# A change to a kernel

A Trainium2 kernel in raw Bass. Each change is traced through the code before it is run; then its result is given, and at the end why.

## The inputs

From the reference program:

~~~python
kernel_name = 'mk_cond_resid_d1_seqx_r4_d7d879'
_drawn_inputs = setup_inputs
def setup_inputs(seed: int=0):
    np.random.seed(seed)
    _w = jnp.asarray
    def _rec_inputs():
        import jax
        import jax.numpy as jnp
        _rk = jax.random.key(seed)
        x = -0.0005207 + 1.001 * jax.random.normal(jax.random.fold_in(_rk, 1), (16, 256, 256), jnp.float32)
        _lenS = 256 - jax.random.randint(jax.random.fold_in(_rk, 7), (16,), 0, max(1, 256 // 4) + 1, jnp.int32)
        _lenS2 = 256 - jax.random.randint(jax.random.fold_in(_rk, 8), (16,), 0, max(1, 256 // 4) + 1, jnp.int32)
        fside_Bx8_0 = jax.random.uniform(jax.random.fold_in(_rk, 11), (16, 8), jnp.float32, 0.0, 0.556406)
        condB_sharedgateprob = jax.random.uniform(jax.random.fold_in(_rk, 12), (16,), jnp.float32, 0.0, 0.794948)
        return (x, fside_Bx8_0, condB_sharedgateprob)
    x, fside_Bx8_0, condB_sharedgateprob = _rec_inputs()
    def _L0_cond_setup():
        import jax, jax.numpy as jnp
        import numpy as np
        E, B, S, D, F = (8, 2, 256, 256, 1024)
        key = jax.random.key(seed)
        ks = jax.random.split(key, 9)
        sc_d = 1.0 / np.sqrt(D)
        sc_f = 1.0 / np.sqrt(F)
        hidden_states = jax.random.normal(ks[0], (B, S, D), dtype=jnp.float32)
        gating_probs = jax.nn.softmax(jax.random.normal(ks[1], (B, E), dtype=jnp.float32), axis=-1)
        shared_gate_prob = jax.nn.sigmoid(jax.random.normal(ks[2], (B, 1), dtype=jnp.float32))
        Wg = jax.random.normal(ks[3], (E, D, F), dtype=jnp.float32) * sc_d
        Wu = jax.random.normal(ks[4], (E, D, F), dtype=jnp.float32) * sc_d
        Wd = jax.random.normal(ks[5], (E, F, D), dtype=jnp.float32) * sc_f
        Sg = jax.random.normal(ks[6], (D, F), dtype=jnp.float32) * sc_d
        Su = jax.random.normal(ks[7], (D, F), dtype=jnp.float32) * sc_d
        Sd = jax.random.normal(ks[8], (F, D), dtype=jnp.float32) * sc_f
        return {'hidden_states': hidden_states, 'gating_probs': gating_probs, 'shared_gate_prob': shared_gate_prob, 'Wg': Wg, 'Wu': Wu, 'Wd': Wd, 'Sg': Sg, 'Su': Su, 'Sd': Sd}
    _L0_cond_all = _L0_cond_setup()
    _L0_cond_in = {k: v for k, v in _L0_cond_all.items() if k in ('Wg', 'Wu', 'Wd', 'Sg', 'Su', 'Sd')}
    del _L0_cond_all
    return {'x': x, 'fside_Bx8_0': fside_Bx8_0, 'condB_sharedgateprob': condB_sharedgateprob, 'L0_cond_Wg': _L0_cond_in['Wg'], 'L0_cond_Wu': _L0_cond_in['Wu'], 'L0_cond_Wd': _L0_cond_in['Wd'], 'L0_cond_Sg': _L0_cond_in['Sg'], 'L0_cond_Su': _L0_cond_in['Su'], 'L0_cond_Sd': _L0_cond_in['Sd']}
def setup_inputs(seed=0):
    import zlib
    import numpy as np
    out = dict(_drawn_inputs(seed))
    spreads = {}
    factors = {}
    for name, (base, spread) in spreads.items():
        noise = np.random.default_rng([zlib.crc32(name.encode()), seed]).standard_normal(out[name].shape)
        drawn = base * np.exp(spread * noise) if base else spread * noise
        out[name] = jnp.asarray(drawn.astype(out[name].dtype))
    for name, factor in factors.items():
        out[name] = (out[name] * factor).astype(out[name].dtype)
    return out
~~~

## The kernel

This version passes the check below. Parts that the changes do not touch are left out, as marked.

~~~python
from contextlib import ExitStack
import concourse.bass as bass
from concourse import mybir
F32 = mybir.dt.float32
F32R = mybir.dt.float32r
ALU = mybir.AluOpType
ACT = mybir.ActivationFunctionType
P = 128
TOKENS = 512
P = 128
TOKENS = 512
SLOTS = 4
AHEAD = 2
D0, D1, A11, A12, S3, A22, S1, S2, S4 = range(9)
A21 = S3
FORMS = 9
RAW_BLOCKS = 4
GATE_FORMS = 7
DA11, DA12, DA22, DS1, DS2, DS3, DS4 = range(7)
B11, T1, B21, T2, B22, T3, T4 = range(7)
X_FORMS = 7
X_SUM_AT = {2: T1, 4: T2, 6: T3, 8: T4}
X_HI_AT = {6: B11, 8: T1, 10: B21, 12: T2, 14: B22, 16: T3, 18: T4}
X_LO_AT = {10: B11, 12: T1, 14: B21, 16: T2, 18: B22, 20: T3, 22: T4}
X_EXPERTS = 3
U3_EXPERT = 3
OPENING_EXPERTS = 4
OPENING_DELAY = 8
HI_IN_UNIT = {7: 9}
HI_BEHIND_UNIT = {1: 3, 2: 4, 3: 5, 4: 6, 5: 7, 6: 8}
DOWN_HI_IN_UNIT = {2: 0, 5: 2, 6: 3, 7: 4}
DOWN_HI_BEHIND_UNIT = {3: 1}
FIRST_X = (B11, B21, B22, T1, T2, T3, T4)
PLAIN = 1
ZERO_MATMULS = 8
SUM_OF = {T1: 0, T2: 1, T3: 2, T4: 3}
H_AT = {B11: 0, T1: 2, B22: 4, B21: 6, T2: 8, T3: 10, T4: 12}
def moe_kernel(nc, xT, w, probs, shared_gate, out):
    TILES, _, DC, _ = xT.shape
    EXPERTS, CHUNKS, _, W_COLS = w.shape
    BATCH, ROUTED = probs.shape
    HALVES = BATCH // TILES
    SEQ = TOKENS // HALVES
    GROUPS = TILES // 2
    PER = EXPERTS * CHUNKS
    PAIRS = CHUNKS // 2
    PER_PAIRS = EXPERTS * PAIRS
    LAST = GROUPS * PER - 1
    LAST_PAIR = (GROUPS - 1) * PER_PAIRS - 1
    BLOCK_COLS = RAW_BLOCKS * P
    G_COLS = GATE_FORMS * P
    W_SLOT = FORMS * P
    assert EXPERTS == ROUTED + 1 and W_COLS == BLOCK_COLS + DC * P and DC == 2 and TILES % 2 == 0
    assert CHUNKS == 8 and SLOTS == 4 and HALVES * TILES == BATCH
    kept_gate = nc.dram_tensor("kept_gate", [EXPERTS, CHUNKS, P, 2, G_COLS], F32, kind="Internal").ap()
    kept_down = nc.dram_tensor("kept_down", [EXPERTS, PAIRS, P, 2, G_COLS], F32, kind="Internal").ap()
    with ExitStack() as ctx:
        def sb(name, shape, dt=F32):
            return ctx.enter_context(nc.sbuf_tensor(name, shape, dt))
        def sem(name):
            return ctx.enter_context(nc.semaphore(name))
# ... lines 62 to 68 left out
        with ExitStack() as opening_only:
            def early(name, shape, dt=F32):
                return opening_only.enter_context(nc.sbuf_tensor(name, shape, dt))
# ... lines 72 to 87 left out
        def gate_forms(s):
            return sb(f"gate_forms{s}", [P, pair_cols], F32R)
# ... lines 90 to 116 left out
        def w_cols(t, s, first, last):
            return t[:, s, first * P : (last + 1) * P]
        def raw_of(s, first, last):
            return w_cols(w_raw, s, first, last)
        def hi_of(s, first, last):
            return w_cols(w_hi, s, first, last)
        def lo_of(s, first, last):
            return w_cols(w_lo, s, first, last)
        chain_ps = ctx.enter_context(nc.psum_tensor("chain_ps", [P, 2, TOKENS], F32))
        side_ps = ctx.enter_context(nc.psum_tensor("side_ps", [P, TOKENS], F32))
        p53_ps = ctx.enter_context(nc.psum_tensor("p53_ps", [P, TOKENS], F32))
        down_ps = ctx.enter_context(nc.psum_tensor("down_ps", [P, 2, DC, TOKENS], F32))
        q2_ps, q4_ps = down_ps[:, 0, 0, :], down_ps[:, 0, 1, :]
        q3_ps, q5_ps = down_ps[:, 1, 0, :], down_ps[:, 1, 1, :]
        x_loaded = [[sem(f"x_loaded{t}{c}") for c in range(DC)] for t in range(2)]
        pair_loaded = [sem(f"pair{g}_loaded") for g in range(1, GROUPS)]
        w_loaded = [sem(f"w_loaded{s}") for s in range(SLOTS)]
        d_loaded = [sem(f"d_loaded{s}") for s in range(SLOTS)]
        kept_stored = [sem(f"kept_stored{s}") for s in range(SLOTS)]
        sums_stored = [sem(f"sums_stored{s}") for s in range(2)]
        gate_loaded = [sem(f"gate_loaded{s}") for s in range(SLOTS)]
        down_loaded = [sem(f"down_loaded{s}") for s in range(2)]
        probs_loaded = sem("probs_loaded")
        shared_loaded = sem("shared_loaded")
        stored = sem("stored")
        w_sums = sem("w_sums")
        w_hi_done = sem("w_hi_done")
        w_lo_done = sem("w_lo_done")
        d_sums = sem("d_sums")
        d_hi_done = sem("d_hi_done")
        d_lo_done = sem("d_lo_done")
        w0_sums = sem("w0_sums")
        w0_hi_done = sem("w0_hi_done")
        w0_lo_done = sem("w0_lo_done")
        w1_hi_done = sem("w1_hi_done")
        w1_lo_done = sem("w1_lo_done")
        w1_gate_lo_done = sem("w1_gate_lo_done")
        b12_hi_done = sem("b12_hi_done")
        b12_lo_done = sem("b12_lo_done")
        x_sums = sem("x_sums")
        x_hi_done = sem("x_hi_done")
        x_lo_done = sem("x_lo_done")
        p1_done = sem("p1_done")
        p2_done = sem("p2_done")
        p3_done = sem("p3_done")
        p4_done = sem("p4_done")
        p5_done = sem("p5_done")
        p6_done = sem("p6_done")
        p7_done = sem("p7_done")
        down_done = [sem(f"down{t}_done") for t in range(2)]
        older_half_done = sem("older_half_done")
        last_half_done = [sem(f"last_half{t}_done") for t in range(2)]
        q_done = {q: sem(f"q{q}_done") for q in range(1, 8)}
        p1_tapped = sem("p1_tapped")
        p5_tapped = sem("p5_tapped")
        u2_tapped = sem("u2_tapped")
        p1_seeded = sem("p1_seeded")
        silu_done = [sem(f"silu{t}_done") for t in range(2)]
        h_hi_done = [sem(f"h{t}_hi_done") for t in range(2)]
        form_hi = [sem(f"form{f}_hi") for f in range(X_FORMS)]
        form_lo = [sem(f"form{f}_lo") for f in range(X_FORMS)]
        h_summed = {f: sem(f"h_sum{f}") for f in (T1, T2, T3, T4)}
# ... lines 179 to 184 left out
        h_lo_done = [sem(f"h{t}_lo_done") for t in range(2)]
# ... lines 186 to 196 left out
        def after(engine, signal, count):
            if not isinstance(count, int) or count > 0:
                engine.wait_ge(signal, count)
        def group(g, e, k):
            return g * PER + e * CHUNKS + k
        def pair(g, e, j):
            return (g - 1) * PER_PAIRS + e * PAIRS + j
        def pair_before(g, e, j):
            if j > 0:
                return g, e, j - 1
            if isinstance(e, int) and e == 0:
                return g - 1, EXPERTS - 1, PAIRS - 1
            return g, e - 1, PAIRS - 1
        def is_last(g, e, j):
            return g == GROUPS - 1 and isinstance(e, int) and e == EXPERTS - 1 and j == PAIRS - 1
        def half_cols(half):
            return slice(half * TOKENS // 2, (half + 1) * TOKENS // 2)
        def is_first(e, j):
            return isinstance(e, int) and e == 0 and j == 0
        USE = 4 * 16
        SUMS_ALL = 2 * 16 * PER_PAIRS // 2
        def kept_all(s):
            return USE * PER // SLOTS + (2 * 16 if s == (CHUNKS - 2) % SLOTS else 0)
        @block.sync
        def _(sp):
            def of(a, e, k):
                if isinstance(e, int):
                    return a[e, k]
                return a[bass.ds(e, 1), k].rearrange("a p c -> (a p) c")
            def kept_of(a, e, k, part, first, last):
                c = slice(first * P, (last + 1) * P)
                if isinstance(e, int):
                    return a[e, k, :, part, c]
                return a[bass.ds(e, 1), k, :, part, c].rearrange("a p c -> (a p) c")
            def both_of(a, e, k):
                if isinstance(e, int):
                    return a[e, k].rearrange("p h c -> p (h c)")
                return a[bass.ds(e, 1), k].rearrange("a p h c -> (a p) (h c)")
            def load_blocks(e, k):
                s = k % SLOTS
                sp.dma_start(raw_of(s, A11, A22), of(w, e, k)[:, 0:BLOCK_COLS]).then_inc(w_loaded[s], 16)
            def load_down(e, k):
                s = k % SLOTS
                sp.dma_start(raw_of(s, D0, D1), of(w, e, k)[:, BLOCK_COLS:]).then_inc(d_loaded[s], 16)
            def load_x(t, c):
                sp.dma_start(acc[:, t, c, :], xT[t, :, c, :]).then_inc(x_loaded[t][c], 16)
            def keep_gate(e, k):
                s = k % SLOTS
                for part, forms in enumerate((w_hi, w_lo)):
                    sp.dma_start(kept_of(kept_gate, e, k, part, 0, GATE_FORMS - 1), w_cols(forms, s, A11, S4).bitcast(F32)).then_inc(
                        kept_stored[s], 16
                    )
            def keep_down(e, k):
                s, j = k % SLOTS, k // 2
                first, last = (DA11, DA11) if k % 2 == 0 else (DA12, DA22)
                for part, forms in enumerate((w_hi, w_lo)):
                    sp.dma_start(
                        kept_of(kept_down, e, j, part, first, last), w_cols(forms, s, D0, D0 + last - first).bitcast(F32)
                    ).then_inc(kept_stored[s], 16)
            def keep_sums(e, j):
                for part, sums in enumerate((d_hi, d_lo)):
                    sp.dma_start(kept_of(kept_down, e, j, part, DS1, DS4), sums[:, j % 2].bitcast(F32)).then_inc(
                        sums_stored[j % 2], 16
                    )
            def load_pair_tile(t):
                sp.dma_start(acc[:, t], xT[t]).then_inc(pair_loaded[t // 2 - 1], 16)
            def first_keeps():
                sp.wait_ge(w_lo_done, 1)
                sp.wait_ge(w1_gate_lo_done, 1)
                load_blocks(0, 5)
                sp.wait_ge(w0_lo_done, 3)
                keep_down(0, 0)
                sp.wait_ge(w_lo_done, 2)
                load_blocks(0, 6)
                sp.wait_ge(w0_lo_done, 4)
                load_blocks(0, 4)
                keep_gate(0, 0)
                sp.wait_ge(w1_lo_done, 1)
                sp.wait_ge(d_sums, 4)
                load_down(0, 4)
                load_down(0, 5)
                keep_gate(0, 1)
                keep_down(0, 1)
                sp.wait_ge(w_lo_done, 3)
                load_blocks(0, 7)
                keep_gate(0, 2)
                keep_down(0, 2)
                sp.wait_ge(d_lo_done, 1)
                keep_sums(0, 0)
                sp.wait_ge(d_sums, 8)
                load_down(0, 6)
                load_down(0, 7)
# ... lines 289 to 292 left out
            def keep(e, k):
                n = group(0, e, k)
                s, j = k % SLOTS, k // 2
                if isinstance(n, int) and n in (4, 6):
                    sp.wait_ge(d_sums, 4 * (j + 1))
                if k % 2 == 1:
                    sp.wait_ge(d_lo_done, e * PAIRS + j + 1)
                else:
                    sp.wait_ge(w_lo_done, n)
                keep_gate(e, k)
                keep_down(e, k)
                if isinstance(e, int) and e == EXPERTS - 1 and k == CHUNKS - 2:
                    for part, forms in enumerate((w_hi, w_lo)):
                        sp.dma_start(last_d21[:, part].bitcast(F32), w_cols(forms, s, D1, D1).bitcast(F32)).then_inc(
                            kept_stored[s], 16
                        )
                if k % 2 == 1:
                    keep_sums(e, j)
            def fetch_gate(e, k):
                s = k % SLOTS
                sp.dma_start(gate_slot[s][:].bitcast(F32), both_of(kept_gate, e, k)).then_inc(gate_loaded[s], 16)
            def fetch_down(e, j):
                sp.dma_start(down_slot[j % 2][:].bitcast(F32), both_of(kept_down, e, j)).then_inc(down_loaded[j % 2], 16)
            def fetch(g, e, k):
                sp.wait_ge(p4_done, group(g, e, k) - 3)
                fetch_gate(e, k)
                if k % 2 == 1:
                    sp.wait_ge(q_done[3], pair(g, e, k // 2) - 1)
                    fetch_down(e, k // 2)
            def first_fetches():
                sp.wait_ge(w_lo_done, PER - 1)
                sp.wait_ge(d_lo_done, PER_PAIRS)
                sp.wait_ge(kept_stored[0], kept_all(0))
# ... lines 326 to 338 left out
            def store(g):
                for t in range(2):
                    if g == 0:
                        sp.wait_ge(added[t], 2)
                    else:
                        sp.wait_ge(u3_added, 2 * g)
                        for number in (2, 3) if t == 0 else (4, 5):
                            sp.wait_ge(finished[number], g)
                    sp.dma_start(out[2 * g + t], acc[:, 2 * g + t]).then_inc(stored, 16)
            def store_block(t, c, signal, count, cols=slice(0, TOKENS)):
                sp.wait_ge(signal, count)
                tile = 2 * (GROUPS - 1) + t
                sp.dma_start(out[tile, :, c, cols], acc[:, tile, c, cols]).then_inc(stored, 16)
# ... lines 352 to 372 left out
            with sp.Fori(1, EXPERTS - 1) as e:
                for k in range(CHUNKS):
# ... lines 375 to 377 left out
                    source = of(w if ahead < CHUNKS else w[1:EXPERTS], e, ahead % CHUNKS)
                    sp.dma_start(raw_of(s, A11, A22), source[:, 0:BLOCK_COLS]).then_inc(w_loaded[s], 16)
                    sp.dma_start(raw_of(s, D0, D1), source[:, BLOCK_COLS:]).then_inc(d_loaded[s], 16)
            for k in range(CHUNKS):
                keep(EXPERTS - 1, k)
# ... lines 383 to 403 left out
        def _(pool):
            def subtract(dst, a, b):
                return nc.gpsimd.tensor_tensor(dst, a, b, ALU.subtract)
            def weight_sums(n, s):
                def step(dst, a, b, op):
                    nc.gpsimd.tensor_tensor(raw_of(s, dst, dst), raw_of(s, a, a), raw_of(s, b, b), op).then_inc(w_sums, 1)
                step(S1, A21, A22, ALU.add)
                step(S3, A11, A21, ALU.subtract)
                pool.wait_ge(w_sums, 4 * n - 3)
                step(S2, S1, A11, ALU.subtract)
                pool.wait_ge(w_sums, 4 * n - 1)
                step(S4, A12, S2, ALU.subtract)
            def down_sums(m, j):
                a, b = (2 * j) % SLOTS, (2 * j + 1) % SLOTS
                s1, s2, s3, s4 = (d_raw[:, j % 2, i * P : (i + 1) * P] for i in range(4))
                nc.gpsimd.tensor_tensor(s1, raw_of(a, D1, D1), raw_of(b, D1, D1), ALU.add).then_inc(d_sums, 1)
                subtract(s3, raw_of(a, D0, D0), raw_of(a, D1, D1)).then_inc(d_sums, 1)
                pool.wait_ge(d_sums, 4 * m + 1)
                subtract(s2, s1, raw_of(a, D0, D0)).then_inc(d_sums, 1)
                pool.wait_ge(d_sums, 4 * m + 3)
                subtract(s4, raw_of(b, D0, D0), s2).then_inc(d_sums, 1)
            def weight_lo(e, k):
                n, s = group(0, e, k), k % SLOTS
                pool.wait_ge(w_hi_done, 2 * n)
                if not isinstance(n, int) or n >= SLOTS:
                    pool.wait_ge(kept_stored[s], USE * (e * (CHUNKS // SLOTS) + k // SLOTS))
                subtract(lo_of(s, D0, S4), raw_of(s, D0, S4), hi_of(s, D0, S4).bitcast(F32)).then_inc(w_lo_done, 1)
            def down_lo(e, j):
                m = e * PAIRS + j
                pool.wait_ge(d_hi_done, m + 1)
                if not isinstance(m, int) or m >= 2:
                    pool.wait_ge(sums_stored[j % 2], 2 * 16 * (e * (PAIRS // 2) + j // 2))
                subtract(d_lo[:, j % 2], d_raw[:, j % 2], d_hi[:, j % 2].bitcast(F32)).then_inc(d_lo_done, 1)
            def x_source(g, form):
                if form in SUM_OF:
                    return x_sum[:, SUM_OF[form]]
                t, c = {B11: (0, 0), B21: (0, 1), B22: (1, 1)}[form]
                return acc[:, 2 * g + t, c, :]
# ... lines 442 to 455 left out
            def x_form_lo(g, form):
                pool.wait_ge(x_hi_done, X_FORMS * g + form + 1)
                subtract(x_lo[:, g % 2, form], x_source(g, form), x_hi[:, g % 2, form].bitcast(F32)).then_inc(x_lo_done, 1)
            def next_x(g, e, k, delay=0):
                at = e * CHUNKS + k - delay
                if g + 1 < GROUPS and at in X_SUM_AT:
                    x_form(g + 1, X_SUM_AT[at])
                if g + 1 < GROUPS and at in X_LO_AT:
                    x_form_lo(g + 1, X_LO_AT[at])
            def next_sums(e, k):
                n = group(0, e, k)
                s = (k + 1) % SLOTS
                if not isinstance(n, int) or n < PER - 1:
                    uses = e * (CHUNKS // SLOTS) + (k + 1) // SLOTS + 1
                    pool.wait_ge(w_loaded[s], 16 * uses)
                    weight_sums(n + 1, s)
            def pair_sums(e, k):
                n = group(0, e, k)
                uses = e * (CHUNKS // SLOTS) + k // SLOTS + 1
                pool.wait_ge(d_loaded[k % SLOTS], 16 * uses)
                pool.wait_ge(d_loaded[(k + 1) % SLOTS], 16 * uses)
                if not isinstance(n, int) or n >= 4:
                    pool.wait_ge(d_hi_done, e * PAIRS + k // 2 - 1)
                down_sums(e * PAIRS + k // 2, k // 2)
            def prepare(e, k):
                next_sums(e, k)
                if k % 2 == 0:
                    pair_sums(e, k)
                weight_lo(e, k)
                if k % 2 == 1:
                    down_lo(e, k // 2)
                if isinstance(e, int) and e < OPENING_EXPERTS:
                    next_x(0, e, k, OPENING_DELAY)
            def part_lo(s, first, last):
                return subtract(lo_of(s, first, last), raw_of(s, first, last), hi_of(s, first, last).bitcast(F32))
            def coefficients():
                pool.wait_ge(shared_loaded, 16)
                nc.gpsimd.tensor_scalar(routed_part[:], shared_sb[:], -1.0, 1.0, ALU.mult, ALU.add).then_inc(coef_steps, 1)
                nc.gpsimd.tensor_copy(coef[:, ROUTED * BATCH :], shared_sb[:]).then_inc(coef_steps, 1)
                pool.wait_ge(probs_loaded, 16)
                pool.wait_ge(coef_steps, 1)
                nc.gpsimd.tensor_tensor(
                    coef[:, 0 : ROUTED * BATCH].rearrange("p (e b) -> p e b", b=BATCH),
                    probs_sb[:].rearrange("p b e -> p e b"),
                    routed_part[:].unsqueeze(1).to_broadcast([P, ROUTED, BATCH]),
                    ALU.mult,
                ).then_inc(coef_steps, 1)
            def plain_chunk_sums():
                def step(dst, a, b, op):
                    nc.gpsimd.tensor_tensor(raw_of(0, dst, dst), raw_of(0, a, a), raw_of(0, b, b), op).then_inc(w0_sums, 1)
                pool.wait_ge(w0_lo_done, 2)
                step(S1, A21, A22, ALU.add)
                step(S3, A11, A21, ALU.subtract)
                pool.wait_ge(w0_sums, 1)
                step(S2, S1, A11, ALU.subtract)
                pool.wait_ge(w0_sums, 3)
                step(S4, A12, S2, ALU.subtract)
            def first_chunks():
                plain_chunk_sums()
                next_sums(0, 0)
                coefficients()
                pool.wait_ge(w_hi_done, 2)
                part_lo(1, S3, S4).then_inc(w_lo_done, 1)
                next_sums(0, 1)
                next_sums(0, 2)
                pool.wait_ge(w_hi_done, 3)
                part_lo(2, D0, A22)
                pool.wait_ge(w_hi_done, 4)
                part_lo(2, S1, S4).then_inc(w_lo_done, 1)
                part_lo(1, D0, D1).then_inc(w1_lo_done, 1)
                pair_sums(0, 0)
                weight_lo(0, 3)
                next_sums(0, 3)
                down_lo(0, 0)
                weight_lo(0, 4)
                pair_sums(0, 2)
                next_sums(0, 4)
                weight_lo(0, 5)
                down_lo(0, 1)
                next_sums(0, 5)
                pair_sums(0, 4)
                weight_lo(0, 6)
                next_sums(0, 6)
                down_lo(0, 2)
                pair_sums(0, 6)
                weight_lo(0, 7)
                next_sums(0, 7)
                down_lo(0, 3)
            def form_lo_of(form, q, count):
                pool.wait_ge(form_hi[form], count)
                subtract(h_forms[:, H_AT[form] + 1], h_full[form][:], h_forms[:, H_AT[form]].bitcast(F32)).then_inc(
                    form_lo[form], 1
                )
            def h_pair(g, e, j):
                n, pc = group(g, e, 2 * j), pair(g, e, j)
                static = isinstance(e, int) and e < X_EXPERTS
                started = not isinstance(pc, int) or pc > 0
                if started:
                    pool.wait_ge(h1_done, n)
                    pool.wait_ge(h_summed[T1], pc)
# ... lines 556 to 583 left out
            def add_u3(g, t):
                pool.wait_ge(tapped[7], g * PER_PAIRS)
                pool.wait_ge(finished[5 if t else 4], g)
                a = acc[:, 2 * g + t, 1, :]
                nc.gpsimd.tensor_tensor(a, u3_sum[:, g % 2], a, ALU.add).then_inc(u3_added, 1)
# ... lines 589 to 617 left out
        def _(pe):
            def product(bank, weights, moving, start, stop, goes_on=False):
                (w_high, w_low), (hi, lo) = weights, moving
                on = dict(skip_group_check=goes_on)
                nc.tensor.matmul(bank, w_high, hi, start=start, stop=False, **on)
                nc.tensor.matmul(bank, w_high, lo, start=False, stop=False, **on)
                return nc.tensor.matmul(bank, w_low, hi, start=False, stop=stop, **on)
            def made(s, form):
                return hi_of(s, form, form), lo_of(s, form, form)
            def two(slot, form):
                return slot[:, form * P : (form + 1) * P], slot[:, G_COLS + form * P : G_COLS + (form + 1) * P]
            def fetched(s, form):
                return two(gate_slot[s], form - A11)
            def x_of(g, form, first):
                if first:
                    pe.wait_ge(x_lo_done, X_FORMS * g + form + 1 if g > 0 else FIRST_X.index(form) + 1)
                return x_hi[:, g % 2, form, :], x_lo[:, g % 2, form, :]
            def p4(g, k, n, first=False):
                pe.wait_ge(up1_done, n + 1 - PLAIN)
                weights = made(k % SLOTS, A22) if g == 0 else fetched(k % SLOTS, A22)
                product(chain_ps[:, k % 2, :], weights, x_of(g, T4, first), start=False, stop=True, goes_on=True).then_inc(
                    p4_done, 1
                )
            def first_w(part):
                pe.wait_ge(w0_lo_done, part + 1)
            def down0(k, start, stop, parts=range(DC), done=None):
                for c in parts:
                    last = product(
                        down_ps[:, 0, c, :], made(k % SLOTS, D0 + c), (h0_hi[:, k % 2], h0_lo[:, k % 2]), start, stop
                    )
                last.then_inc(down_done[0] if done is None else done, 1)
            def down1(k, start, stop, parts=range(DC), done=None):
                for c in parts:
                    last = product(down_ps[:, 1, c, :], made(k % SLOTS, D0 + c), (h1_hi[:], h1_lo[:]), start, stop)
                last.then_inc(down_done[1] if done is None else done, 1)
            def p1_of(n, k):
                s = k % SLOTS
                if isinstance(n, int) and n == 1:
                    pe.wait_ge(w1_gate_lo_done, 1)
                    pe.wait_ge(silu_done[0], 1)
                else:
                    pe.wait_ge(w_lo_done, n)
                    pe.wait_ge(h_lo_done[0], n - 1)
                product(chain_ps[:, k % 2, :], made(s, A11), x_of(0, B11, False), start=True, stop=True).then_inc(p1_done, 1)
            def p5_of(n, k):
                opening = isinstance(n, int) and n == 1
                if opening:
                    pe.wait_ge(w_lo_done, 1)
                    pe.wait_ge(silu_done[1], 1)
                else:
                    pe.wait_ge(gate1_done, n - PLAIN)
                product(p53_ps[:], made(k % SLOTS, S1), x_of(0, T1, opening), start=True, stop=True).then_inc(p5_done, 1)
            def p6_of(n, k):
                pe.wait_ge(p1_tapped, n + 1 - PLAIN)
                opening = isinstance(n, int) and n == 1
                product(
                    chain_ps[:, k % 2, :], made(k % SLOTS, S2), x_of(0, T2, opening), start=False, stop=True, goes_on=True
                ).then_inc(p6_done, 1)
            def p2_of(n, k):
                pe.wait_ge(h_lo_done[1], n)
                product(side_ps[:], made(k % SLOTS, A12), x_of(0, B21, False), start=True, stop=True).then_inc(p2_done, 1)
            def p3_of(n, k):
                pe.wait_ge(p5_tapped, n + 1 - PLAIN)
                product(
                    p53_ps[:], made(k % SLOTS, S4), x_of(0, B22, False), start=False, stop=True, goes_on=True
                ).then_inc(p3_done, 1)
            def p7_of(n, k):
                pe.wait_ge(u2_tapped, n + 1 - PLAIN)
                opening = isinstance(n, int) and n == 1
                product(
                    chain_ps[:, k % 2, :], made(k % SLOTS, S3), x_of(0, T3, opening), start=False, stop=True, goes_on=True
                ).then_inc(p7_done, 1)
            def plain_chunk():
                gate0, up0, gate1, up1 = chain_ps[:, 1, :], chain_ps[:, 0, :], p53_ps[:], side_ps[:]
                a11_hi, a11_lo = made(0, A11)
# ... lines 693 to 706 left out
                product(gate1, made(0, A12), b22, start=False, stop=True).then_inc(p3_done, 1)
                product(up1, made(0, A22), b22, start=False, stop=True).then_inc(p7_done, 1)
                b21 = x_of(0, B21, True)
                product(gate0, made(0, A12), b21, start=False, stop=True).then_inc(p2_done, 1)
                product(up0, made(0, A22), b21, start=False, stop=True).then_inc(p4_done, 1)
            def first_units():
                plain_chunk()
                p1_of(1, 1)
                p5_of(1, 1)
                p6_of(1, 1)
                p3_of(1, 1)
                p2_of(1, 1)
                p7_of(1, 1)
                pe.wait_ge(h_lo_done[1], 1)
                first_w(2)
                pe.wait_ge(x_lo_done, FIRST_X.index(T4) + 1)
                down1(0, start=True, stop=False)
            def unit(e, k):
                n = group(0, e, k)
                p4(0, (k - 1) % CHUNKS, n - 1, first=isinstance(n, int) and n == 2)
                p1_of(n, k)
                p5_of(n, k)
                pe.wait_ge(h_lo_done[0], n - 1)
                down0((k - 2) % CHUNKS, start=isinstance(n, int) and n == 2, stop=False)
                p6_of(n, k)
                p2_of(n, k)
                p3_of(n, k)
                p7_of(n, k)
                pe.wait_ge(h_lo_done[1], n)
                if isinstance(n, int) and n == 2:
                    pe.wait_ge(w1_lo_done, 1)
                down1((k - 1) % CHUNKS, start=False, stop=False)
            Q_OF = {1: (DA11, B11), 2: (DA12, B21), 3: (DS4, B22), 4: (DA22, T4), 5: (DS1, T1), 6: (DS2, T2), 7: (DS3, T3)}
            OPENING_DOWN = {
# ... lines 741 to 745 left out
            SUM_BANK = {2: q2_ps, 3: q3_ps, 4: q4_ps, 5: q5_ps}
# ... lines 747 to 773 left out
                def of_form(form):
                    pe.wait_ge(form_lo[form], LAST_PAIR + 1)
                    return h_forms[:, H_AT[form]], h_forms[:, H_AT[form] + 1]
# ... lines 777 to 791 left out
            def two_groups(g, e, j):
# ... lines 793 to 797 left out
                def down_step(number):
# ... lines 799 to 801 left out
                    for tile, k, c in OPENING_DOWN.get(number, ()):
                        if k < CHUNKS - 1:
                            pe.wait_ge(h_lo_done[0], PER - CHUNKS + k + 1)
                            down0(k, start=False, stop=False, parts=(c,), done=None if c == 1 else older_half_done)
                        elif tile == 0:
                            pe.wait_ge(h_lo_done[0], PER)
                            down0(k, start=False, stop=True, parts=(c,), done=last_half_done[0] if c == 1 else None)
                        else:
                            pe.wait_ge(h_lo_done[1], PER)
                            down1(k, start=False, stop=True, parts=(c,), done=last_half_done[1] if c == 1 else None)
                def p1(n, k):
                    uses = (g - 1) * (PER // SLOTS) + e * (CHUNKS // SLOTS) + k // SLOTS + 1
                    pe.wait_ge(gate_loaded[k % SLOTS], 16 * uses)
                    if opening and k == 0:
                        pe.wait_ge(h_lo_done[0], n - 1)
                    else:
                        pe.wait_ge(silu_done[0], n)
                    product(
                        chain_ps[:, k % 2, :], fetched(k % SLOTS, A11), x_of(g, B11, first and k == 0), start=True, stop=True
                    ).then_inc(p1_done, 1)
                def p5(n, k):
                    if opening and k == 0:
                        pe.wait_ge(gate1_done, n - PLAIN)
                    else:
                        pe.wait_ge(h1_done, n)
                    product(
                        p53_ps[:], fetched(k % SLOTS, S1), x_of(g, T1, first and k == 0), start=True, stop=True
                    ).then_inc(p5_done, 1)
                def p6(n, k):
                    pe.wait_ge(p1_seeded, n - PER + 1)
                    product(
                        chain_ps[:, k % 2, :], fetched(k % SLOTS, S2), x_of(g, T2, first and k == 0), start=False, stop=True, goes_on=True
                    ).then_inc(p6_done, 1)
                def p2(k):
                    product(
                        chain_ps[:, 1 - k % 2, :], fetched(k % SLOTS, A12), x_of(g, B21, first and k == 0), start=False, stop=True, goes_on=True
                    ).then_inc(p2_done, 1)
                def p7(n, k):
                    pe.wait_ge(u4_done, n - PER + 1)
                    product(
                        chain_ps[:, k % 2, :], fetched(k % SLOTS, S3), x_of(g, T3, first and k == 0), start=False, stop=True, goes_on=True
                    ).then_inc(p7_done, 1)
                def p3(k):
                    product(
                        p53_ps[:], fetched(k % SLOTS, S4), x_of(g, B22, first and k == 0), start=False, stop=True, goes_on=True
                    ).then_inc(p3_done, 1)
# ... lines 848 to 887 left out
        def _(act):
            def weight_hi(e, k, part):
                n, s = group(0, e, k), k % SLOTS
                act.wait_ge(w_sums, 4 * n)
                act.wait_ge(d_loaded[s], 16 * (e * (CHUNKS // SLOTS) + k // SLOTS + 1))
                after(act, down_done[0], n - SLOTS + 1)
                if not isinstance(n, int) or n >= SLOTS:
                    act.wait_ge(kept_stored[s], USE * (e * (CHUNKS // SLOTS) + k // SLOTS))
                first, last = (D0, A22) if part == 0 else (S1, S4)
                nc.scalar.copy(hi_of(s, first, last), raw_of(s, first, last)).then_inc(w_hi_done, 1)
            def down_hi(e, j):
                m = e * PAIRS + j
                act.wait_ge(d_sums, 4 * (m + 1))
                if not isinstance(m, int) or m >= 2:
                    act.wait_ge(sums_stored[j % 2], 2 * 16 * (e * (PAIRS // 2) + j // 2))
                nc.scalar.copy(d_hi[:, j % 2], d_raw[:, j % 2]).then_inc(d_hi_done, 1)
            def ahead_of(e, k):
                return (e, k + AHEAD) if k + AHEAD < CHUNKS else (e + 1, k + AHEAD - CHUNKS)
# ... lines 906 to 919 left out
            def next_x(g, e, k, delay=0):
                at = e * CHUNKS + k - delay
                if g + 1 < GROUPS and isinstance(e, int) and at in X_HI_AT:
                    x_form_hi(g + 1, X_HI_AT[at])
            def h1_hi_of(n):
                act.wait_ge(h1_done, n + 1)
                after(act, down_done[1], n)
                nc.scalar.copy(h1_hi[:], side_ps[:]).then_inc(h_hi_done[1], 1)
            def h0_hi_of(n, k, full=None):
                act.wait_ge(h0_done, n + 1)
                after(act, down_done[0], n - 1)
                nc.scalar.copy(h0_hi[:, k % 2], chain_ps[:, k % 2, :] if full is None else full).then_inc(h_hi_done[0], 1)
            def tap5(n):
                act.wait_ge(p5_done, n + 1 - PLAIN)
                after(act, up1_done, n - PLAIN)
                nc.scalar.copy(tap_p5[:], p53_ps[:]).then_inc(p5_tapped, 1)
            def tap1(n, k):
                act.wait_ge(p1_done, n + 1 - PLAIN)
                after(act, gate0_done, n - PLAIN)
                nc.scalar.copy(tap_p1[:], chain_ps[:, k % 2, :]).then_inc(p1_tapped, 1)
            def tap_u2_of(n, k):
                act.wait_ge(p6_done, n + 1 - PLAIN)
                after(act, gate1_done, n - PLAIN)
                nc.scalar.copy(tap_u2[:], chain_ps[:, k % 2, :]).then_inc(u2_tapped, 1)
            def silu_of(t, n):
                act.wait_ge((gate0_done, gate1_done)[t], n + 1 - PLAIN)
                after(act, (h0_done, h1_done)[t], n)
                nc.scalar.activation(silu[:, t], gate[:, t], ACT.Silu).then_inc(silu_done[t], 1)
            def both_hi(n):
                weight_hi(n // CHUNKS, n % CHUNKS, 0)
                weight_hi(n // CHUNKS, n % CHUNKS, 1)
            def unit(e, k):
                n = group(0, e, k)
                early = isinstance(n, int) and n < CHUNKS
                if early:
                    chunk, behind = HI_IN_UNIT.get(n), HI_BEHIND_UNIT.get(n)
                    down_pair, down_behind = DOWN_HI_IN_UNIT.get(n), DOWN_HI_BEHIND_UNIT.get(n)
                    chunk = None if chunk is None else divmod(chunk, CHUNKS)
                    down_pair = None if down_pair is None else divmod(down_pair, PAIRS)
                else:
                    chunk, behind, down_behind = ahead_of(e, k), None, None
                    if isinstance(n, int) and n + AHEAD >= PER:
                        chunk = None
                    down_pair = (chunk[0], chunk[1] // 2) if chunk and k % 2 == 1 else None
                h1_hi_of(n - 1)
                tap1(n, k)
                tap5(n)
                h0_hi_of(n - 1, k - 1)
                if chunk:
                    weight_hi(*chunk, 0)
                tap_u2_of(n, k)
                if chunk:
                    weight_hi(*chunk, 1)
                if down_pair:
                    down_hi(*down_pair)
                if isinstance(e, int) and e < OPENING_EXPERTS:
                    next_x(0, e, k, OPENING_DELAY)
                silu_of(0, n)
                silu_of(1, n)
                if behind is not None:
                    both_hi(behind)
                if down_behind is not None:
                    down_hi(0, down_behind)
            def form_hi_of(form, number, ready, count, pc, full=None):
                act.wait_ge(ready, count)
                after(act, q_done[number], pc)
                nc.scalar.copy(h_forms[:, H_AT[form]], h_full[form][:] if full is None else full).then_inc(form_hi[form], 1)
            def silu1(n):
                act.wait_ge(p3_done, n + 1)
                nc.scalar.activation(p53_ps[:], p53_ps[:], ACT.Silu).then_inc(silu_done[1], 1)
# ... lines 990 to 993 left out
                def seed(n, k):
                    act.wait_ge(p1_done, n + 1 - PLAIN)
                    act.wait_ge(h0_done, n)
                    nc.scalar.copy(chain_ps[:, 1 - k % 2, :], chain_ps[:, k % 2, :]).then_inc(p1_seeded, 1)
                def silu0(n, k):
                    act.wait_ge(p2_done, n + 1)
                    act.wait_ge(h0_done, n)
                    nc.scalar.activation(silu[:, 0], chain_ps[:, 1 - k % 2, :], ACT.Silu).then_inc(silu_done[0], 1)
# ... lines 1002 to 1032 left out
            def first_w_hi(first, last):
                nc.scalar.copy(hi_of(0, first, last), raw_of(0, first, last)).then_inc(w0_hi_done, 1)
            def second_w_hi(first, last, signal):
                nc.scalar.copy(hi_of(1, first, last), raw_of(1, first, last)).then_inc(signal, 1)
            def first_units():
                x_form_hi(0, B11)
# ... lines 1039 to 1049 left out
                first_w_hi(S1, S4)
                act.wait_ge(d_loaded[0], 16)
                first_w_hi(D0, D1)
                act.wait_ge(d_loaded[1], 16)
                second_w_hi(D0, D1, w_hi_done)
                x_form_hi(0, T2)
# ... lines 1056 to 1100 left out
        def _(dve):
            def coef_of(g, e, t, half):
                c = e * BATCH + (2 * g + t) * HALVES + half
                return coef[:, c : c + 1] if isinstance(c, int) else coef[:, bass.ds(c, 1)]
            def half_of(half):
                return slice(half * SEQ, (half + 1) * SEQ)
            def weighed(dst, a, b, g, e, t, signal):
                for half in range(HALVES):
                    s = half_of(half)
                    ins = nc.vector.scalar_tensor_tensor(
                        dst[:, s], a[:, s], coef_of(g, e, t, half), b[:, s], ALU.mult, ALU.mult
                    )
                ins.then_inc(signal, 1)
            def plus(dst, a, b):
                return nc.vector.tensor_tensor(dst, a, b, ALU.add)
            def minus(dst, a, b):
                return nc.vector.tensor_tensor(dst, a, b, ALU.subtract)
            def h0(g, e, k, n, dst=None):
                dve.wait_ge(p4_done, n + 1)
                dve.wait_ge(silu_done[0], n + 1)
                bank = chain_ps[:, k % 2, :]
                weighed(bank if dst is None else dst, silu[:, 0], bank, g, e, 0, h0_done)
            def h1_made(e, n):
                dve.wait_ge(silu_done[1], n + 1)
                if isinstance(n, int) and n == 0:
                    dve.wait_ge(p7_done, 1)
                else:
                    dve.wait_ge(up1_done, n + 1 - PLAIN)
                weighed(side_ps[:], silu[:, 1], side_ps[:], 0, e, 1, h1_done)
            def h1(g, e, n, dst):
                dve.wait_ge(silu_done[1], n + 1)
                dve.wait_ge(up1_done, n + 1 - PLAIN)
                weighed(dst, silu[:, 1], p53_ps[:], g, e, 1, h1_done)
            def h0_lo_of(n, k, full=None):
                dve.wait_ge(h_hi_done[0], n + 1)
                after(dve, down_done[0], n - 1)
                full = chain_ps[:, k % 2, :] if full is None else full
                minus(h0_lo[:, k % 2], full, h0_hi[:, k % 2].bitcast(F32)).then_inc(h_lo_done[0], 1)
            def h1_lo_of(n):
                dve.wait_ge(h_hi_done[1], n + 1)
                after(dve, down_done[1], n)
                minus(h1_lo[:], side_ps[:], h1_hi[:].bitcast(F32)).then_inc(h_lo_done[1], 1)
            def gate0(n):
                dve.wait_ge(p2_done, n + 1)
                dve.wait_ge(p1_tapped, n + 1 - PLAIN)
                after(dve, silu_done[0], n)
                plus(gate[:, 0], tap_p1[:], side_ps[:]).then_inc(gate0_done, 1)
            def gate1(n):
                dve.wait_ge(p3_done, n + 1)
                dve.wait_ge(u2_tapped, n + 1 - PLAIN)
                after(dve, silu_done[1], n)
                plus(gate[:, 1], tap_u2[:], p53_ps[:]).then_inc(gate1_done, 1)
            def up1_made(n, k):
                dve.wait_ge(p7_done, n + 1)
                dve.wait_ge(p5_tapped, n + 1 - PLAIN)
                dve.wait_ge(gate0_done, n + 1 - PLAIN)
                plus(side_ps[:], tap_p5[:], chain_ps[:, k % 2, :]).then_inc(up1_done, 1)
            def add(t, c):
                if c == 1:
                    dve.wait_ge(last_half_done[t], 1)
                else:
                    dve.wait_ge(down_done[t], PER)
                a = acc[:, t, c, :]
                plus(a, down_ps[:, t, c, :], a).then_inc(added[t], 1)
            def unit(e, k):
                n = group(0, e, k)
                h1_lo_of(n - 1)
                h0(0, e if k > 0 else e - 1, (k - 1) % CHUNKS, n - 1)
                h0_lo_of(n - 1, k - 1)
                gate0(n)
                gate1(n)
                up1_made(n, k)
                h1_made(e, n)
            def u4(n, k):
                dve.wait_ge(p6_done, n + 1 - PLAIN)
                dve.wait_ge(p5_tapped, n + 1 - PLAIN)
                plus(p53_ps[:], tap_p5[:], chain_ps[:, k % 2, :]).then_inc(u4_done, 1)
            def up1(n, k):
                dve.wait_ge(p7_done, n + 1)
                plus(silu[:, 1], tap_p5[:], chain_ps[:, k % 2, :]).then_inc(up1_done, 1)
            def form_lo_of(form, count, full=None):
                dve.wait_ge(form_hi[form], count)
                full = h_full[form][:] if full is None else full
                minus(h_forms[:, H_AT[form] + 1], full, h_forms[:, H_AT[form]].bitcast(F32)).then_inc(form_lo[form], 1)
            def tap(number, g, pc, first):
                dve.wait_ge(q_done[number], pc + 1)
                if number == 7 and first:
                    after(dve, u3_added, 2 * (g - 2))
                    ins = nc.vector.tensor_copy(u3_sum[:, g % 2], side_ps[:])
                else:
                    into = {1: acc[:, 2 * g, 0, :], 6: acc[:, 2 * g + 1, 0, :], 7: u3_sum[:, g % 2]}[number]
                    ins = plus(into, side_ps[:], into)
                ins.then_inc(tapped[number], 1)
            def finish_q(number, g, into):
                dve.wait_ge(q_done[number], g * PER_PAIRS)
                if number == 2:
                    dve.wait_ge(tapped[1], g * PER_PAIRS)
                elif number == 5:
                    dve.wait_ge(tapped[6], g * PER_PAIRS)
                elif number == 3:
                    dve.wait_ge(finished[5], g)
                bank = {2: q2_ps, 3: q3_ps, 4: q4_ps, 5: q5_ps}[number]
                for dst in into:
                    ins = plus(dst, bank, dst)
                ins.then_inc(finished[number], 1)
            def two_groups(g, e, j):
# ... lines 1207 to 1240 left out
                if opening:
                    dve.wait_ge(w_lo_done, PER - 1)
                    dve.wait_ge(d_lo_done, PER_PAIRS)
                else:
# ... lines 1245 to 1263 left out
            def w_lo_of(first, last, parts):
                dve.wait_ge(w0_hi_done, parts)
                minus(lo_of(0, first, last), raw_of(0, first, last), hi_of(0, first, last).bitcast(F32)).then_inc(
                    w0_lo_done, 1
                )
            def first_forms():
# ... lines 1270 to 1272 left out
                def x_lo_of(form):
                    dve.wait_ge(x_hi_done, FIRST_X.index(form) + 1)
                    minus(x_lo[:, 0, form], full[form], x_hi[:, 0, form].bitcast(F32)).then_inc(x_lo_done, 1)
                def x_sum_of(i, a, b):
                    minus(sums[i], a, b).then_inc(x_sums, 1)
                x_lo_of(B11)
                w_lo_of(A11, A12, 1)
                w_lo_of(A21, A22, 2)
                dve.wait_ge(b12_hi_done, 1)
                minus(x_lo[:, 1, B11], x[0][1], x_hi[:, 1, B11].bitcast(F32)).then_inc(b12_lo_done, 1)
                dve.wait_ge(x_loaded[0][0], 16)
                dve.wait_ge(x_loaded[1][0], 16)
# ... lines 1285 to 1292 left out
                dve.wait_ge(w1_hi_done, 1)
                minus(lo_of(1, A11, A12), raw_of(1, A11, A12), hi_of(1, A11, A12).bitcast(F32)).then_inc(w1_gate_lo_done, 1)
                dve.wait_ge(x_loaded[0][1], 16)
                dve.wait_ge(x_sums, 2)
# ... lines 1297 to 1307 left out
            def first_steps():
                gate1(1)
                gate0(1)
                up1_made(1, 1)
                h0_lo_of(0, 0)
                h1_made(0, 1)
                w_lo_of(S3, S4, 5)
            def last_pair():
# ... lines 1316 to 1330 left out
                dve.wait_ge(tapped[6], LAST_PAIR)
                plus(a[1][0], q5_ps, a[1][0]).then_inc(finished[5], 1)
                dve.wait_ge(u3_added, 2 * g)
                plus(a[1][1], q5_ps, a[1][1]).then_inc(finished[5], 1)
                dve.wait_ge(q_done[3], count)
                dve.wait_ge(finished[5], g)
                plus(a[1][0], q3_ps, a[1][0]).then_inc(finished[3], 1)
                dve.wait_ge(side_done, 1)
                dve.wait_ge(finished[5], g + 1)
                plus(a[1][1], side_ps[:], a[1][1]).then_inc(side_added, 1)
                dve.wait_ge(q_done[2], count)
                dve.wait_ge(tapped[1], LAST_PAIR)
                plus(a[0][0], q2_ps, a[0][0]).then_inc(finished[2], 1)
                dve.wait_ge(q_done[4], count)
                for half in range(2):
                    cols = half_cols(half)
                    plus(a[0][1][:, cols], q4_ps[:, cols], a[0][1][:, cols]).then_inc(finished[4], 1)
            nc.vector.memset(warm[:], 0.0).then_inc(warm_set, 1)
            nc.vector.memset(zeros[:].bitcast(F32), 0.0).then_inc(zeros_set, 1)
# ... lines 1350 to 1363 left out
def kernel(x, fside_Bx8_0, condB_sharedgateprob, L0_cond_Wg, L0_cond_Wu, L0_cond_Wd, L0_cond_Sg, L0_cond_Su, L0_cond_Sd):
# ... lines 1365 to 1371 left out
    def up(a):
        return a.reshape(-1, dc, P, chunks, P).transpose(0, 3, 2, 1, 4).reshape(-1, chunks, P, d)
    def down(a):
        return a.reshape(-1, chunks, P, d)
# ... lines 1376 to 1388 left out
    args = [nc.dram_tensor(n, a.shape, mybir.dt.from_np(a.dtype), kind="ExternalInput").ap() for n, a in arrays.items()]
    out = nc.dram_tensor("outT", xT.shape, F32, kind="ExternalOutput").ap()
# ... lines 1391 to 1395 left out
~~~

## The check

Each version is built for the chip and then run in the instruction-level simulator with its race detector on. The run must end, and the outputs must be finite and agree with the reference within bounds. A version can fail by a data race, a semaphore race, a deadlock, NaN or inf, wrong values, a read of memory that it has not written, or a refusal by the build. The simulator fills memory that was never written with NaN and refuses most reads of bytes that still belong to an earlier tile.

## Change 1, to the kernel above

~~~diff
--- before.py
+++ after.py
@@ -151,6 +151,7 @@
         w1_hi_done = sem("w1_hi_done")
         w1_lo_done = sem("w1_lo_done")
         w1_gate_lo_done = sem("w1_gate_lo_done")
+        w2_first_lo_done = sem("w2_first_lo_done")
         b12_hi_done = sem("b12_hi_done")
         b12_lo_done = sem("b12_lo_done")
         x_sums = sem("x_sums")
@@ -519,15 +520,15 @@
                 next_sums(0, 1)
                 next_sums(0, 2)
                 pool.wait_ge(w_hi_done, 3)
-                part_lo(2, D0, A22)
+                part_lo(2, D0, A22).then_inc(w2_first_lo_done, 1)
                 pool.wait_ge(w_hi_done, 4)
                 part_lo(2, S1, S4).then_inc(w_lo_done, 1)
                 part_lo(1, D0, D1).then_inc(w1_lo_done, 1)
-                pair_sums(0, 0)
                 weight_lo(0, 3)
                 next_sums(0, 3)
                 down_lo(0, 0)
                 weight_lo(0, 4)
+                pool.wait_ge(d_sums, 4)
                 pair_sums(0, 2)
                 next_sums(0, 4)
                 weight_lo(0, 5)
@@ -655,6 +656,9 @@
                 if isinstance(n, int) and n == 1:
                     pe.wait_ge(w1_gate_lo_done, 1)
                     pe.wait_ge(silu_done[0], 1)
+                elif isinstance(n, int) and n == 2:
+                    pe.wait_ge(w2_first_lo_done, 1)
+                    pe.wait_ge(h_lo_done[0], 1)
                 else:
                     pe.wait_ge(w_lo_done, n)
                     pe.wait_ge(h_lo_done[0], n - 1)
@@ -665,6 +669,8 @@
                     pe.wait_ge(w_lo_done, 1)
                     pe.wait_ge(silu_done[1], 1)
                 else:
+                    if isinstance(n, int) and n == 2:
+                        pe.wait_ge(w_lo_done, 2)
                     pe.wait_ge(gate1_done, n - PLAIN)
                 product(p53_ps[:], made(k % SLOTS, S1), x_of(0, T1, opening), start=True, stop=True).then_inc(p5_done, 1)
             def p6_of(n, k):
~~~

### Trace

1. Hunks in order.
   - A semaphore `w2_first_lo_done` is added.
   - In the Pool `first_chunks`, `part_lo(2, D0, A22)` now increments it (slot 2 of `w_lo`, first six forms).
   - In the same function `pair_sums(0, 0)` is removed. It reads D0/D1 of slots 0 and 1, writes `d_raw[:, 0]` and increments `d_sums`. A `pool.wait_ge(d_sums, 4)` is added before `pair_sums(0, 2)`.
   - In PE `p1_of`, n = 2 waits on `w2_first_lo_done` >= 1 and `h_lo_done[0]` >= 1 instead of `w_lo_done` >= 2.
   - In PE `p5_of`, n = 2 gains `w_lo_done` >= 2.

2. Does p1 for chunk 2 read weights that are ready? It reads `made(2, A11)`. With D0, D1, A11, A12, S3, A22 as 0..5, `part_lo(2, D0, A22)` writes low A11. It follows `pool.wait_ge(w_hi_done, 3)`, and the matching high copy covers `first, last = (D0, A22)`. The subtract reads that high form, so its completion increment stands behind both operands. The increment is attached to the Pool instruction itself, which the Trainium skill states as firing at completion. This closes for A11.

3. Does any other product of unit 2 lose its cover? p5 reads S1, number 6, which the second part writes: `part_lo(2, S1, S4).then_inc(w_lo_done, 1)`. That is the second `w_lo_done` increment, after `part_lo(1, S3, S4)`. The added `pe.wait_ge(w_lo_done, 2)` precedes p5, and p6, p2, p3, p7 follow in the PE stream. `w_lo_done` is 2 only after both. Closed by the added line in `p5_of`.

4. Is the PSUM bank for p1(2) free? `p1_of(2, 2)` starts `chain_ps[:, 0, :]`. The old count `n - 1` for `h_lo_done[0]` was 1, and the new constant is also 1. The `p4(0, 1, 1, first=True)` before it writes bank 1. No bank order has changed.

5. Who now makes the sums of pair 0? `down_sums` is the printed producer of `d_sums`, four increments per pair: s1, s3, s2, s4. Formerly m = 0 came from `pair_sums(0, 0)`, giving 1..4; m = 1 comes from `pair_sums(0, 2)`, whose inner waits are `4 * m + 1` = 5 and `4 * m + 3` = 7. Those constants need four earlier increments.

6. Could another engine supply these four? The diff adds no instruction on DVE or ACT, and no hunk touches the left-out parts of `first_forms` or `first_units`. An unchanged extra producer would be in the earlier version too. There the exact boundaries, `sp.wait_ge(d_sums, 4)` before `load_down(0, 4)` and `sp.wait_ge(d_sums, 8)` before `load_down(0, 6)`, protect slots 0,1 and then 2,3, and `act.wait_ge(d_sums, 4 * (m + 1))` counts four per pair. Four extra increments would have let these pass a pair early. The added code therefore has a consumer and no printed producer.

7. Pool by hand after the change: `weight_lo(0, 3)` waits for `w_hi_done` >= 6, `next_sums(0, 3)` waits for the reload of slot 0, then `down_lo(0, 0)` executes `pool.wait_ge(d_hi_done, 1)`. The first `d_hi_done` increment comes from `down_hi(0, 0)`, placed in ACT unit 2 by `DOWN_HI_IN_UNIT = {2: 0, ...}`. It waits for `d_sums` >= 4, with the value at 0.

8. Does anything break that wait? Pool's next producer is `pair_sums(0, 2)`, behind `down_lo(0, 0)`, `weight_lo(0, 4)` and the new `pool.wait_ge(d_sums, 4)`. Even past `down_lo`, the new wait would guard the instructions that alone could raise the count. ACT stops in unit 2 before `silu_of(0, 2)`, so DVE and PE stop shortly after. SP also stops in `first_keeps` at `sp.wait_ge(d_sums, 4)`. The cycle is Pool on `d_hi_done`, ACT on `d_sums`, `d_sums` on Pool.

9. Could uninitialised `d_raw` be read first? Its reader is the copy in `down_hi`, after the unmet wait; `down_lo` is likewise held. The stale bytes are not reached. Parts of `first_keeps` and `first_units` are left out, but no wait there can create the missing increments.

10. Weighing: the chunk 2 split in p1 and p5 is covered. The removed `pair_sums(0, 0)` leaves `d_sums` at zero on every schedule, and the engines block before stale sums are read or outputs finish. The forecast is a deadlock in the opening expert. The remaining doubt is a producer among unseen lines, which the count boundaries speak against.

Verdict before the run: it deadlocks (chance of passing: 4 in 100).

### Result

The version deadlocked.

~~~text
DeadlockException: Deadlock detected!
simulate(): machine quiescent with 42 timeline(s) still parked — deadlock:
  core 0 I-11190: parked on SemWait { wait: SyncWait { sync_type: semaphore, id: 172, ant_name: Some("silu1_done"), wait_mode: sem_ge_imm, wait_value: Some(3), wait_reg: None }, receive_overhead_ns: 11 }
  core 0 I-1316: parked on SemWait { wait: SyncWait { sync_type: semaphore, id: 134, ant_name: Some("d_hi_done"), wait_mode: sem_ge_imm, wait_value: Some(1), wait_reg: None }, receive_overhead_ns: 35 }
  core 0 I-3797: parked on SemWait { wait: SyncWait { sync_type: semaphore, id: 167, ant_name: Some("p1_tapped"), wait_mode: sem_ge_imm, wait_value: Some(3), wait_reg: None }, receive_overhead_ns: 29 }
~~~

## Trying a fix

Steps 5 and 7 found it: Pool's wait for `d_hi_done` >= 1 in `down_lo(0, 0)` is the parked I-1316; `silu1_done` >= 3 and `p1_tapped` >= 3 are downstream. A repair must supply pair 0's four `d_sums` increments before `down_lo(0, 0)`; the old place does so.

~~~diff
--- before.py
+++ after.py
@@ -525,4 +525,5 @@
                 part_lo(2, S1, S4).then_inc(w_lo_done, 1)
                 part_lo(1, D0, D1).then_inc(w1_lo_done, 1)
+                pair_sums(0, 0)
                 weight_lo(0, 3)
                 next_sums(0, 3)
~~~

`pair_sums(0, 0)` again raises `d_sums` from 0 to 4, so `down_hi(0, 0)` and SP pass, and pair 1 starts from the count its inner waits 5 and 7 assume. The added Pool wait for 4 follows its producers and is harmless. The split of chunk 2 stays: p1 has its own semaphore and p5 waits for `w_lo_done` 2. The remaining risk is a fault that the deadlock hid, which seems small. Chance of passing: 95 in 100.

The patched version passed the check.

The pass confirms that the missing `d_sums` increments were the only fault the check met; the version was not run on a chip. The patch cures it: the sums are computed before `down_lo(0, 0)`. It gives up the removal of `pair_sums(0, 0)` from Pool and keeps the chunk 2 split. The kept `pool.wait_ge(d_sums, 4)` is now redundant. A place just after `weight_lo(0, 3)` would likely serve too.

## Why change 1 failed

The deciding rule comes from the code: a wait for 4 needs four increments, and their producer must not stand behind a wait that depends on them. In the kernel before change 1, `pair_sums(0, 0)` preceded `down_lo(0, 0)` in Pool's order. The same waits would hang a chip (not run).

The trace in hindsight. The forecast of the deadlock was right, by the right cause; steps 5 to 8 decided it. Step 2 rested partly on left-out lines: the printed `first_units` shows one increment of `w_hi_done`, from `second_w_hi(D0, D1, w_hi_done)`, so the meaning of the count 3 cannot be fully recounted. The patched version's pass bears that split out for the simulator. The doubt in step 10 about an unseen `d_sums` producer is settled by Pool's parked wait and by the repair, which adds exactly four increments. The message excerpt prints neither ACT's wait on `d_sums` nor the SP stop of step 8; both are read from the code.

To carry over. When a change removes a block that increments a counting semaphore and leaves or adds waits on the same count, find who now makes those increments, and check that this producer is not behind a wait that depends on them.
